# Transformer block: causal self-attention, cross-attention and a gated feed-forward network

A Trainium2 kernel in Tile, and a series of changes to it. Each change is traced through the code, then its result is given.

The kernel cuts the tokens of two batches into five chunks and takes each through causal self-attention, cross-attention and a five-matrix feed-forward network. A first part runs chunk 0's attention while `survey` checks whether the feed-forward weights fit in bf16, and a runtime `tc.If` then selects `feed_forward_exact` or `feed_forward`. In either branch `beside` interleaves the attention of later chunks (the work) with the feed-forward of earlier ones (the filler): each work step yields a credit, and the filler is advanced while its summed cost is below the credit. `in_order` chains the instructions of PE, DVE and ACT into the order in which the code emits them, while Tile supplies the waits and gives tiles their slots. PSUM has three banks of tag "f", four scores banks and one output bank, and the weight slices stream through the four buffers of tag "wf".

## The inputs

The reference program's inputs, by name, type and shape:

~~~text
x: float32 [2, 1024, 256]
ctx_1024: float32 [2, 77, 256]
mask_SxS2_bf1: bool [1024, 77]
L0_attn_w_qkv: float32 [256, 768]
L0_attn_w_proj: float32 [256, 256]
L0_xattn_Wq: float32 [256, 256]
L0_xattn_bq: float32 [256]
L0_xattn_Wk: float32 [256, 256]
L0_xattn_bk: float32 [256]
L0_xattn_Wv: float32 [256, 256]
L0_xattn_bv: float32 [256]
L0_xattn_Wo: float32 [256, 256]
L0_xattn_bo: float32 [256]
L0_ffn_w1_w: float32 [1024, 256]
L0_ffn_w1_s: float32 [1024]
L0_ffn_w2_w: float32 [1024, 256]
L0_ffn_w2_s: float32 [1024]
L0_ffn_h1_w: float32 [1024, 1024]
L0_ffn_h1_s: float32 [1024]
L0_ffn_h2_w: float32 [1024, 1024]
L0_ffn_h2_s: float32 [1024]
L0_ffn_w3_w: float32 [256, 1024]
L0_ffn_w3_s: float32 [256]
~~~

## The kernel

This version passes the check below.

~~~python
from contextlib import ExitStack, contextmanager
from types import SimpleNamespace
import concourse.bass as bass
import concourse.tile as tile
from concourse import mybir
from concourse._compat import with_exitstack
from concourse.masks import make_causal_mask, make_identity
F32 = mybir.dt.float32
BF16 = mybir.dt.bfloat16
U8 = mybir.dt.uint8
U16 = mybir.dt.uint16
I32 = mybir.dt.int32
AF = mybir.ActivationFunctionType
ALU = mybir.AluOpType
AX = mybir.AxisListType
PSUM = bass.MemoryType.PSUM
P = 128
B, T, C, L = 2, 1024, 256, 77
H, D = 16, 16
NG = 4
DV = D + 1
NT = T // P
KC = C // P
FF = 1024
FC = FF // P
KT = 4
KB = KT * P
CHUNKS = ((0, 0, 2), (0, 2, 2), (1, 0, 4), (0, 4, 4), (1, 4, 4))
SLICE = 1024
N12, NH, N3 = FC // 2, FC, 2
NEG = -3.0e38
EPS = 1e-5
@with_exitstack
def kernel_body(ctx: ExitStack, tc: tile.TileContext, a: dict, out: bass.AP):
    nc = tc.nc
    def pool(name, bufs=1, side="left", **kw):
        return ctx.enter_context(tc.tile_pool(name=name, bufs=bufs, side=side, **kw))
    const = pool("const")
    xpool = pool("x")
    wself = pool("wself")
    wcross = pool("wcross")
    keys = pool("keys")
    queries = pool("queries")
    pl = SimpleNamespace()
    @contextmanager
    def part():
        with ExitStack() as mine:
            for name, bufs in (("small", 4), ("work", 2), ("probs", 2)):
                setattr(pl, name, mine.enter_context(tc.tile_pool(name=name, bufs=bufs)))
            for name, bufs in (("ps_u", 1), ("ps_o", 1), ("ps_f", 3)):
                setattr(pl, name, mine.enter_context(tc.tile_pool(name=name, bufs=bufs, space=PSUM)))
            yield mine
    def behind(ins, other, reason):
        tc.add_manual_dep(
            ins,
            other.name,
            mybir.DependencyInfo(mybir.DependencyClass.NoSync, mybir.DependencyReason.DATA),
            reason=reason,
        )
    class Engine:
        strict = False
        def __init__(self, engine):
            self.engine, self.last = engine, None
        def __getattr__(self, name):
            def emit(*args, **kw):
                ins = getattr(self.engine, name)(*args, **kw).ins
                if self.strict and self.last is not None:
                    behind(ins, self.last, "the order of the program")
                self.last = ins
                return ins
            return emit
    pe, dve, act = (Engine(e) for e in (nc.tensor, nc.vector, nc.scalar))
    matmul, filling = pe.matmul, pe.matmul
    @contextmanager
    def in_order():
        for e in (pe, dve, act):
            e.last = None
        Engine.strict = True
        yield
        Engine.strict = False
    def tiled(calls):
        first = None
        for args, kw in calls:
            if first is None or Engine.strict:
                first = matmul(*args, **kw)
                continue
            with tc.high_priority():
                behind(matmul(*args, **kw), first, "one set")
    def bank(name="pm"):
        return pl.ps_f.tile([P, 512], F32, tag="f", name=name)
    def scores_bank(name="su"):
        return [pl.ps_u.tile([P, 2, 512], F32, tag=f"u{i}", name=name) for i in range(2)]
    ident = const.tile([P, P], F32, name="ident")
    make_identity(nc, ident)
    ident_h = const.tile([P, P], BF16, name="ident_h")
    make_identity(nc, ident_h)
    causal = const.tile([P, P], BF16, name="causal")
    make_causal_mask(nc, causal, mask_val=NEG)
    minus_half = const.tile([P, 4], F32, name="minus_half")
    nc.gpsimd.memset(minus_half, -0.5)
    residual = [xpool.tile([P, C], F32, name=f"x_{i}", tag=f"x_{i}") for i in range(3 * KT)]
    xs = {}
    for n, (b, t0, nt) in enumerate(CHUNKS):
        for i in range(nt):
            xs[b, t0 + i] = residual[(0, 2, 4, 8, 0)[n] + i]
    def load_x(b, t):
        nc.sync.dma_start(xs[b, t], a["x"][b, t * P : (t + 1) * P, :])
    load_x(0, 0)
    wqkv = wself.tile([P, KC, 3 * C], F32, name="wqkv")
    nc.scalar.dma_start(wqkv, a["w_qkv"].rearrange("(k p) n -> p k n", p=P))
    rope = wself.tile([P, 2, NT, 2, D], F32, name="rope")
    nc.sync.dma_start(rope, a["rope"])
    for t in range(1, KT):
        load_x(0, t)
    wproj = wself.tile([P, KC, C], F32, name="wproj")
    nc.sync.dma_start(wproj, a["w_proj"].rearrange("(k p) n -> p k n", p=P))
    qk_pads = []
    for i in range(2):
        pad = wself.tile([P, 2, H, 32], F32, name=f"qk_pad{i}")
        nc.gpsimd.memset(pad, 0.0)
        nc.gpsimd.memset(pad[:, 1, :, D : D + 1], -1.0)
        qk_pads.append(pad)
    m_pad, mx_pad = (wself.tile([P, H, 32], F32, name=name) for name in ("m_pad", "mx_pad"))
    for pad in (m_pad, mx_pad):
        nc.gpsimd.memset(pad, 0.0)
    wq = wcross.tile([P, KC, NG, P], F32, name="wq")
    wo = wcross.tile([P, KC, C], F32, name="wo")
    bq = wcross.tile([P, NG], F32, name="bq")
    bk = wcross.tile([P, NG], F32, name="bk")
    bo = wcross.tile([1, C], F32, name="bo")
    ones = wcross.tile([1, P], F32, name="ones")
    nc.gpsimd.memset(ones, 1.0)
    maskq = wcross.tile([P, NT, L], BF16, name="maskq")
    maskk = wcross.tile([P, T], BF16, name="maskk")
    nc.gpsimd.memset(maskk, NEG)
    sc = wcross.tile([P, 4, FC], F32, name="sc")
    s3 = wcross.tile([P, C], F32, name="s3")
    kx = [wcross.tile([P, NG, P], F32, name=f"kx_{b}") for b in range(B)]
    vx = [wcross.tile([P, H * DV + 16], F32, name=f"vx_{b}") for b in range(B)]
    def values_of(v, h):
        return v[..., h * DV : h * DV + 32]
    def heads_of(v):
        return v[..., : H * DV].rearrange("p (h d) -> p h d", h=H)
    def cross_keys():
        with ExitStack() as first:
            wkv = first.enter_context(tc.tile_pool(name="wkv", bufs=1))
            ctx_sb = wkv.tile([L, B, C], F32, name="ctx_sb")
            nc.sync.dma_start(ctx_sb, a["ctx"].rearrange("b l c -> l b c"))
            wk = wkv.tile([P, KC, NG, P], F32, name="wk")
            nc.sync.dma_start(wk, a["wkT"].rearrange("(k p) (g n) -> p k g n", p=P, g=NG))
            wv = wkv.tile([P, KC, C], F32, name="wv")
            nc.sync.dma_start(wv, a["wvT"].rearrange("(k p) n -> p k n", p=P))
            bv = wkv.tile([1, C], F32, name="bv")
            for w, name in ((bk, "bk"), (bv, "bv"), (bq, "bq"), (bo, "bo")):
                nc.sync.dma_start(w, a[name])
            mask_u8 = wkv.tile([P, NT, L], U8, name="mask_u8")
            nc.sync.dma_start(mask_u8, a["mask"].rearrange("(t p) l -> p t l", p=P))
            maskT_u8 = wkv.tile([L, T], U8, name="maskT_u8")
            nc.sync.dma_start(maskT_u8, a["maskT"])
            nc.sync.dma_start(wq, a["wqT"].rearrange("(k p) (g n) -> p k g n", p=P, g=NG))
            nc.sync.dma_start(wo, a["woT"].rearrange("(k p) n -> p k n", p=P))
            dve.tensor_scalar(maskq, mask_u8, 1.0, -NEG, ALU.subtract, ALU.mult)
            dve.tensor_scalar(maskk[:L], maskT_u8, 1.0, -NEG, ALU.subtract, ALU.mult)
            dve.tensor_scalar(bq, bq, 0.25, None, ALU.mult)
            for b in range(B):
                ct = wkv.tile([P, KC, L], F32, name=f"ctxT_{b}")
                pt = bank("pt")
                for k in range(KC):
                    pe.transpose(pt[:, k * L : (k + 1) * L], ctx_sb[:, b, k * P : (k + 1) * P], ident[:L, :L])
                dve.tensor_copy(ct, pt[:, : KC * L].rearrange("p (k l) -> p k l", k=KC))
                yield 1
                nc.gpsimd.memset(kx[b], 0.0)
                pm = bank()
                for g in range(NG):
                    for k in range(KC):
                        matmul(
                            pm[:, g * P : g * P + L], wk[:, k, g, :], ct[:, k, :], start=(k == 0), stop=(k == KC - 1)
                        )
                for g in range(NG):
                    act.activation(kx[b][:, g, :L], pm[:, g * P : g * P + L], AF.Identity, bias=bk[:, g : g + 1])
                yield 1
                nc.gpsimd.memset(vx[b], 1.0)
                pm = bank()
                for k in range(KC):
                    matmul(pm[:L, :C], ct[:, k, :], wv[:, k, :], start=(k == 0), stop=False)
                matmul(pm[:L, :C], ones[:, :L], bv, start=False, stop=True)
                act.copy(heads_of(vx[b])[:L, :, :D], pm[:L, :C].rearrange("p (h d) -> p h d", h=H))
                yield 1
    def add_residual(xt, ps, mv):
        dve.tensor_tensor(xt, ps, xt, ALU.add)
        stats = pl.small.tile([P, 6], F32, tag="stats", name="stats")
        dve.bn_stats(stats, xt)
        dve.bn_aggr(mv, stats)
    def normalize(tiles, mv):
        rstd = pl.small.tile([P, len(tiles)], F32, tag="rstd", name="rstd")
        nc.gpsimd.tensor_scalar(rstd, mv[:, :, 1], EPS, None, ALU.add)
        nc.gpsimd.tensor_tensor(rstd, rstd, minus_half[:, : len(tiles)], ALU.pow)
        for i, xt in enumerate(tiles):
            dve.tensor_scalar(xt, xt, mv[:, i, 0:1], rstd[:, i : i + 1], ALU.subtract, ALU.mult)
    def transposed_tokens(b, t0, n, name="xTc"):
        xT = pl.work.tile([P, KC, n * P], F32, tag=name, name=name, bufs=1)
        for k in range(KC):
            pt = bank("pt")
            for i in range(n):
                pe.transpose(pt[:, i * P : (i + 1) * P], xs[b, t0 + i][:, k * P : (k + 1) * P], ident)
            dve.tensor_copy(xT[:, k, :], pt[:, : n * P])
            yield 0.12 * n
        return xT
    def skewed(n, *stages):
        for t in range(n + len(stages) - 1):
            for s, stage in enumerate(stages):
                if 0 <= t - s < n:
                    yield stage(t - s)
    def turned_maxima(pad):
        pt = bank("pt")
        for g in range(NG):
            pe.transpose(pt[:, g * P : (g + 1) * P], pad[:, 4 * g : 4 * g + 4, :].rearrange("p h d -> p (h d)"), ident)
        return pt
    def add_maxima(pt, q, cols):
        dve.tensor_tensor(q[:, :, cols], pt.rearrange("p (g n) -> p g n", g=NG), q[:, :, cols], ALU.add)
    def finish(b, t0, n, osb, w, bias):
        ys, yTs = {}, {}
        mv = pl.small.tile([P, n, 2], F32, tag="mv", name="mv")
        def divided(i):
            pt = bank("pt")
            for g in range(NG):
                pe.transpose(pt[:, g * P : (g + 1) * P], osb[:, g, i * P : (i + 1) * P], ident)
            pov = pt.rearrange("p (h d) -> p h d", h=H)
            rec = pl.small.tile([P, H, 1], F32, tag="rec", name="rec")
            dve.reciprocal(rec, pov[:, :, D : D + 1])
            ys[i] = pl.work.tile([P, C], F32, tag="y", name="y")
            dve.tensor_tensor(
                ys[i].rearrange("p (h d) -> p h d", h=H), pov[:, :, :D], rec.to_broadcast([P, H, D]), ALU.mult
            )
            return 0.5
        def turned(i):
            pt = bank("pt")
            for k in range(KC):
                pe.transpose(pt[:, k * P : (k + 1) * P], ys[i][:, k * P : (k + 1) * P], ident)
            yTs[i] = pl.work.tile([P, KC, P], F32, tag="yT", name="yT")
            act.copy(yTs[i], pt[:, : KC * P].rearrange("p (k n) -> p k n", k=KC))
            return 0.4
        def projected(i):
            pm = bank()
            for k in range(KC):
                matmul(pm[:, :C], yTs[i][:, k, :], w[:, k, :], start=(k == 0), stop=(bias is None and k == KC - 1))
            if bias is not None:
                matmul(pm[:, :C], ones, bias, start=False, stop=True)
            add_residual(xs[b, t0 + i], pm[:, :C], mv[:, i, :])
            return 0.4
        yield from skewed(n, divided, turned, projected)
        normalize([xs[b, t0 + i] for i in range(n)], mv)
        yield 3
    kTs = [keys.tile([P, NG, KB], F32, name=f"kT{i}") for i in range(3)]
    vs = [keys.tile([P, KT, H * DV + 16], F32, name=f"v{i}") for i in range(3)]
    for t in vs:
        nc.gpsimd.memset(t, 1.0)
    kT, v = ({(0, 0): t[0], (1, 0): t[1], (0, 1): t[2], (1, 1): t[2]} for t in (kTs, vs))
    qs = [queries.tile([P, NG, KB], F32, name=f"q{i}") for i in range(2)]
    turn = [0]
    def sooner_first():
        x = turn[0]
        return 2 * x, 2 * x + 1, 2 - 2 * x, 3 - 2 * x
    def exponentials(su, cols):
        n = cols.stop - cols.start
        halves = [pl.probs.tile([P, 2, n], F32, tag=f"pr{i}", name=f"pr{i}") for i in range(2)]
        turn[0] = 1 - turn[0]
        x, y = turn[0], 1 - turn[0]
        dve.tensor_copy(halves[y], su[y][:, :, cols])
        act.activation(halves[x], su[x][:, :, cols], AF.Exp)
        act.activation(halves[y], halves[y], AF.Exp)
        return halves
    def largest(to, su, groups, r):
        first, other = (t[:, :, : groups * r].rearrange("p j (g r) -> p j g r", g=groups) for t in su)
        if not Engine.strict:
            aside = pl.probs.tile([P, 2, KB], F32, tag="pr1", name="aside")[:, :, : groups * r]
            aside = aside.rearrange("p j (g r) -> p j g r", g=groups)
            act.copy(aside, other)
            other = aside
        dve.tensor_reduce(to[:, :2], first, AX.X, ALU.max)
        dve.tensor_reduce(to[:, 2:], other, AX.X, ALU.max)
    starving = [True]
    phase = [""]
    def project(b, t0, n, q):
        kb = t0 // KT
        half = D // 2
        xTs = {}
        def turned_tokens(i):
            pt = bank("pt")
            for k in range(KC):
                pe.transpose(pt[:, k * P : (k + 1) * P], xs[b, t0 + i][:, k * P : (k + 1) * P], ident)
            xTs[i] = pl.work.tile([P, KC, P], F32, tag="xT", name="xT")
            act.copy(xTs[i], pt[:, : KC * P].rearrange("p (k n) -> p k n", k=KC))
            return 0.3
        def queries_and_keys(i):
            t, pad = t0 + i, qk_pads[i % 2]
            pq = bank("pq")
            for k in range(KC):
                matmul(pq, xTs[i][:, k, :], wqkv[:, k, : 2 * C], start=(k == 0), stop=(k == KC - 1))
            qk4 = pq.rearrange("p (s h d) -> p s h d", s=2, h=H)
            turned = pl.work.tile([P, 2, H, D], F32, tag="turned", name="turned", bufs=1)
            for lo, hi in ((0, half), (half, 0)):
                dve.tensor_tensor(
                    turned[:, :, :, lo : lo + half],
                    qk4[:, :, :, hi : hi + half],
                    rope[:, 1, t, :, lo : lo + half].unsqueeze(2).to_broadcast([P, 2, H, half]),
                    ALU.mult,
                )
            dve.tensor_tensor(
                pad[:, :, :, :D], qk4, rope[:, 0, t].unsqueeze(2).to_broadcast([P, 2, H, D]), ALU.mult
            )
            add = nc.gpsimd if b or t0 else dve
            add.tensor_tensor(pad[:, :, :, :D], pad[:, :, :, :D], turned, ALU.add)
            return 0.3
        def its_values(i):
            pv = bank("pv")
            for k in range(KC):
                matmul(pv[:, :C], xTs[i][:, k, :], wqkv[:, k, 2 * C :], start=(k == 0), stop=(k == KC - 1))
            act.copy(heads_of(v[b, kb][:, (t0 + i) % KT])[:, :, :D], pv[:, :C].rearrange("p (h d) -> p h d", h=H))
            return 0.3
        def padded(s):
            def of_tile(i):
                pt = bank("pt")
                for g in range(NG):
                    pe.transpose(
                        pt[:, g * P : (g + 1) * P],
                        qk_pads[i % 2][:, s, 4 * g : 4 * g + 4, :].rearrange("p h d -> p (h d)"),
                        ident,
                    )
                pt = pt.rearrange("p (g n) -> p g n", g=NG)
                if s:
                    at = (t0 + i) % KT
                    act.copy(kT[b, kb][:, :, at * P : (at + 1) * P], pt)
                else:
                    dve.tensor_copy(q[:, :, i * P : (i + 1) * P], pt)
                return 0.3
            return of_tile
        def both(*stages):
            return lambda i: sum(stage(i) for stage in stages)
        yield from skewed(n, turned_tokens, both(queries_and_keys, its_values), both(padded(0), padded(1)))
    def spans_of(t):
        kb, i = divmod(t, KT)
        spans = [(kk, 0, KB) for kk in range(kb)]
        if i:
            spans.append((kb, 0, i * P))
        return spans + [(kb, i * P, (i + 1) * P)]
    def maxima(b, t0, n, q):
        late = None
        for i in range(n):
            cols = slice(i * P, (i + 1) * P)
            spans = spans_of(t0 + i)
            part = pl.small.tile([P, len(spans), NG, 4], F32, tag="part", name="part")
            for m, (kk, c0, c1) in enumerate(spans):
                diagonal = m == len(spans) - 1
                r = c1 - c0
                gs = 512 // r
                for g0 in range(0, NG, gs):
                    gm = min(gs, NG - g0)
                    su = scores_bank()
                    calls = []
                    if diagonal:
                        for j in range(4):
                            to = su[j // 2][:, j % 2, :].rearrange("p (g n) -> p g n", g=NG)
                            mask = causal.unsqueeze(1).to_broadcast([P, NG, P])
                            calls.append(((to, ident_h, mask), dict(start=True, stop=False)))
                    for gi in range(gm):
                        for j in range(4):
                            rows = slice(32 * j, 32 * j + 32)
                            calls.append(
                                (
                                    (
                                        su[j // 2][:, j % 2, gi * r : (gi + 1) * r],
                                        q[rows, g0 + gi, cols],
                                        kT[b, kk][rows, g0 + gi, c0:c1],
                                    ),
                                    dict(start=not diagonal, stop=(not diagonal or gi == gm - 1)),
                                )
                            )
                    tiled(calls)
                    turned = turned_maxima(m_pad) if late else None
                    largest(part[:, m, g0 : g0 + gm, :].rearrange("p g j -> p j g"), su, gm, r)
                    if late:
                        add_maxima(turned, q, late)
                        late = None
                    phase[0] = "maxima"
                    yield (1.6 if starving[0] else 2.6) * gm * r / KB
            dve.tensor_reduce(m_pad[:, :, D], part.rearrange("p n g j -> p (g j) n"), AX.X, ALU.max)
            late = cols
            phase[0] = "maxima"
            yield 0.3 if i < n - 1 else 1.6
        add_maxima(turned_maxima(m_pad), q, late)
        yield 1.2
    def weights_and_values(n, steps, q, fill):
        late, po = None, [None]
        def weigh(g, first, last, pr, heads, q0):
            if first:
                po[0] = pl.ps_o.tile([P, n * P], F32, tag="o", name="po")
            tiled(
                ((po[0][32 * j : 32 * j + 32, q0:], heads(j), pr[j // 2][:, j % 2]), dict(start=first, stop=last))
                for j in range(4)
            )
            if last:
                dve.tensor_copy(q[:, g, :], po[0])
        for g, first, last, scores, weights, heads, q0 in steps:
            su = scores_bank()
            tiled(scores(su))
            pr = weights(su)
            if late:
                weigh(*late)
            late = (g, first, last, pr, heads, q0)
            phase[0] = "values"
            yield fill * (n * P - q0) / KB
        weigh(*late)
        phase[0] = ""
        yield 0.8
    def values(b, t0, n, q):
        nk = t0 + n
        def step(g, k):
            q0 = max(0, k - t0) * P
            at = k % KT
            def scores(su):
                for j in sooner_first():
                    rows = slice(32 * j, 32 * j + 32)
                    key = kT[b, k // KT][rows, g, at * P : (at + 1) * P]
                    yield (su[j // 2][:, j % 2, q0 : n * P], key, q[rows, g, q0:]), dict(start=True, stop=True)
            def weights(su):
                pr = exponentials(su, slice(q0, n * P))
                if k >= t0:
                    for half in (pr[turn[0]], pr[1 - turn[0]]):
                        nc.gpsimd.affine_select(
                            out=half[:, :, :P],
                            in_=half[:, :, :P],
                            compare_op=ALU.is_ge,
                            fill=0.0,
                            base=0,
                            pattern=[[0, 2], [1, P]],
                            channel_multiplier=-1,
                        )
                return pr
            def heads(j):
                return values_of(v[b, k // KT][:, at], 4 * g + j)
            return g, k == 0, k == nk - 1, scores, weights, heads, q0
        yield from weights_and_values(n, [step(g, k) for g in range(NG) for k in range(nk)], q, 0.0)
    def cross(b, t0, n, qx):
        x1T = yield from transposed_tokens(b, t0, n)
        for g in range(NG):
            pm = bank()
            for k in range(KC):
                matmul(pm[:, : n * P], wq[:, k, g, :], x1T[:, k, :], start=(k == 0), stop=(k == KC - 1))
            act.activation(qx[:, g, :], pm[:, : n * P], AF.Identity, bias=bq[:, g : g + 1], scale=0.25)
            yield 0.2
        late = None
        for i in range(n):
            cols = slice(i * P, (i + 1) * P)
            su = scores_bank()
            calls = []
            for j in range(4):
                to = su[j // 2][:, j % 2, : NG * L].rearrange("p (g l) -> p g l", g=NG)
                mask = maskq[:, t0 + i, :].unsqueeze(1).to_broadcast([P, NG, L])
                calls.append(((to, ident_h, mask), dict(start=True, stop=False)))
            for g in range(NG):
                for j in range(4):
                    rows = slice(32 * j, 32 * j + 32)
                    calls.append(
                        (
                            (su[j // 2][:, j % 2, g * L : (g + 1) * L], qx[rows, g, cols], kx[b][rows, g, :L]),
                            dict(start=False, stop=(g == NG - 1)),
                        )
                    )
            tiled(calls)
            turned = turned_maxima(mx_pad) if late else None
            top = pl.small.tile([P, NG, 4], F32, tag="top", name="top")
            largest(top.rearrange("p g j -> p j g"), su, NG, L)
            if late:
                add_maxima(turned, qx, late)
            dve.tensor_scalar(mx_pad[:, :, D], top.rearrange("p g j -> p (g j)"), NEG / 3, None, ALU.max)
            late = cols
            phase[0] = "maxima"
            yield 1.6
        add_maxima(turned_maxima(mx_pad), qx, late)
        yield 0.8
        def step(g):
            def scores(su):
                mask = maskk[:, t0 * P : (t0 + n) * P]
                for j in sooner_first():
                    yield (su[j // 2][:, j % 2, : n * P], ident_h, mask), dict(start=True, stop=False)
                for j in sooner_first():
                    rows = slice(32 * j, 32 * j + 32)
                    yield (su[j // 2][:, j % 2, : n * P], kx[b][rows, g, :], qx[rows, g, :]), dict(start=False, stop=True)
            def weights(su):
                return exponentials(su, slice(0, n * P))
            return g, True, True, scores, weights, lambda j: values_of(vx[b], 4 * g + j), 0
        yield from weights_and_values(n, [step(g) for g in range(NG)], qx, 0.4)
        yield from finish(b, t0, n, qx, wo, bo)
    def slices_of(w, dtype):
        for i in range(N12 + 2 * NH + N3):
            t = pl.wffn.tile([P, SLICE], dtype, tag="wf", name="wf")
            nc.sync.dma_start(t, w[i])
            yield t
    def gated(pg, pu, hid, f):
        gate = pl.acts.tile(list(pg.shape), F32, tag="gate", name="gate", bufs=2)
        act.activation(gate, pg, AF.Silu, scale=sc[:, 0, f : f + 1])
        dve.scalar_tensor_tensor(hid[:, f, :], pu, sc[:, 1, f : f + 1], gate, ALU.mult, ALU.mult)
    deferred = []
    def later(steps, do):
        if not attending[0]:
            do()
            return
        deferred.append([steps, do])
    def stepped():
        for entry in deferred:
            entry[0] -= 1
        extra = 0.0
        while deferred and deferred[0][0] <= 0:
            extra += deferred.pop(0)[1]() or 0.0
        return extra
    attending = [False]
    def evicted(pf, nxt, s, f):
        if phase[0] == "maxima":
            act.activation(nxt[:, f, :], pf, AF.Identity, scale=sc[:, s, f : f + 1])
        else:
            dve.tensor_scalar(nxt[:, f, :], pf, sc[:, s, f : f + 1], None, ALU.mult)
    def hidden(pf, nxt, s, f, alone):
        if alone:
            act.activation(nxt[:, f, :], pf, AF.Gelu, scale=sc[:, s, f : f + 1])
            return
        dve.tensor_scalar(nxt[:, f, :], pf, sc[:, s, f : f + 1], None, ALU.mult)
        if f % 4 == 3:
            act.activation(nxt[:, f - 3 : f + 1, :], nxt[:, f - 3 : f + 1, :], AF.Gelu)
    def summed(pf, xt, mv):
        o = pl.acts.tile([P, C], F32, tag="o", name="o")
        dve.tensor_tensor(o, pf[:, :C], s3, ALU.mult)
        add_residual(xt, o, mv)
    def written(b, t0, n, mv):
        normalize([xs[b, t0 + i] for i in range(n)], mv)
        for i in range(n):
            nc.sync.dma_start(out[b, (t0 + i) * P : (t0 + i + 1) * P, :], xs[b, t0 + i])
        written_out.add((b, t0))
    def feed_forward(b, t0, n, alone):
        slices = slices_of(a["wf"], F32)
        x2T = yield from transposed_tokens(b, t0, n, "x2T")
        hid = pl.acts.tile([P, FC, n * P], F32, tag="hid", name="hid")
        for f in range(FC):
            if f % 2 == 0:
                w = next(slices).rearrange("p (f s k n) -> p f s k n", f=2, s=2, k=KC)
            pg, pu = (bank(name)[:, : n * P] for name in ("pg", "pu"))
            for s, ps in ((0, pg), (1, pu)):
                for k in range(KC):
                    filling(ps, w[:, f % 2, s, k, :], x2T[:, k, :], start=(k == 0), stop=(k == KC - 1))
                if s:
                    gated(pg, pu, hid, f)
                yield 0.43 * n
        for s in (2, 3):
            nxt = pl.acts.tile([P, FC, n * P], F32, tag="hid" if s == 3 else "mid", name="nxt")
            for f in range(FC):
                w = next(slices).rearrange("p (k n) -> p k n", k=FC)
                pf = bank("pf")[:, : n * P]
                for k in range(FC):
                    filling(pf, w[:, k, :], hid[:, k, :], start=(k == 0), stop=(k == FC - 1))
                    if k % 2:
                        yield 0.43 * n
                hidden(pf, nxt, s, f, alone)
            hid = nxt
        w3 = [next(slices).rearrange("p (k n) -> p k n", n=C) for _ in range(N3)]
        per = FC // N3
        mv = pl.small.tile([P, n, 2], F32, tag="mv", name="mv")
        for i in range(n):
            pf = bank("pf")
            for k in range(FC):
                filling(
                    pf[:, :C],
                    hid[:, k, i * P : (i + 1) * P],
                    w3[k // per][:, k % per, :],
                    start=(k == 0),
                    stop=(k == FC - 1),
                )
            summed(pf, xs[b, t0 + i], mv[:, i, :])
            yield 3.44
        written(b, t0, n, mv)
    def word_halves(x):
        both = x.bitcast(BF16).rearrange("p k (n two) -> p k n two", two=2)
        return both[..., 1], both[..., 0]
    def planes_of(x, mid):
        upper, lower = word_halves(x)
        return upper, mid, lower
    def split(x, mid, k, spare=False):
        upper, lower = word_halves(x)
        left = pl.acts.tile([P, 1, x.shape[-1]], F32, tag="left", name="left", bufs=2)
        sub = nc.gpsimd if spare else dve
        sub.tensor_tensor(left[:, 0, :], x[:, k, :], upper[:, k, :], ALU.subtract)
        left_upper = word_halves(left)[0][:, 0, :]
        if phase[0] == "values":
            nc.gpsimd.tensor_copy(mid[:, k, :], left_upper)
            dve.tensor_tensor(lower[:, k, :], left[:, 0, :], left_upper, ALU.subtract)
        else:
            act.copy(mid[:, k, :], left_upper)
            nc.gpsimd.tensor_tensor(lower[:, k, :], left[:, 0, :], left_upper, ALU.subtract)
    def planes_summed(sums, K, step, early):
        runs = [[(p, k) for k in range(early) for p in range(3)]] if early else []
        if len(sums) > 1:
            runs += [[(p, k) for k in range(early, K)] for p in range(3)]
        else:
            runs += [[(p, k) for k in range(early, K) for p in range(3)]]
        for r, products in enumerate(runs):
            while deferred and early and r == 1:
                yield None
            for ps, operands in sums:
                for m, (p, k) in enumerate(products):
                    filling(
                        ps,
                        *operands(p, k),
                        start=(r == 0 and m == 0),
                        stop=(r == len(runs) - 1 and m == len(products) - 1),
                    )
                    if m % 2:
                        yield 2 * step
    prepared, through, behind_gate = {}, set(), []
    def prepare(b, t0, n):
        x2T = yield from transposed_tokens(b, t0, n, "x2T")
        xmid = pl.acts.tile([P, KC, n * P], BF16, tag="xmid", name="xmid")
        for k in range(KC):
            split(x2T, xmid, k)
        prepared[b, t0] = planes_of(x2T, xmid)
        yield 1.5
    def feed_forward_exact(b, t0, n, alone):
        slices = slices_of(wh, BF16)
        N = n * P
        step = 0.215 * n / KT
        if (b, t0) not in prepared:
            yield from prepare(b, t0, n)
        planes = prepared[b, t0]
        def layer(name):
            x = pl.acts.tile([P, FC, N], F32, tag=name, name=name)
            mid = pl.acts.tile([P, FC, N], BF16, tag=name + "m", name=name + "m")
            return x, mid
        def batch(x, mid, f0):
            def activated():
                act.activation(x[:, f0 : f0 + 4, :], x[:, f0 : f0 + 4, :], AF.Gelu)
                return 2.7 if phase[0] == "values" else 0.0
            def in_parts(f):
                def do():
                    split(x, mid, f)
                    split(x, mid, f + 1)
                return do
            if phase[0] == "maxima":
                activated()
                wait = 1
            else:
                later(1, activated)
                wait = 2
            later(wait, in_parts(f0))
            later(wait + (phase[0] == "maxima"), in_parts(f0 + 2))
        def weighted_by(w, planes):
            return lambda p, k: (w[:, k, :], planes[p][:, k, :])
        hid, mid = layer("hid")
        for f in range(FC):
            if f % 2 == 0:
                w = next(slices).rearrange("p (f s k n) -> p f s k n", f=2, s=2, k=KC)
            pg, pu = (bank(name)[:, :N] for name in ("pg", "pu"))
            sums = [(ps, weighted_by(w[:, f % 2, s], planes)) for s, ps in ((0, pg), (1, pu))]
            for group in [sums] if f == 0 else [[x] for x in sums]:
                yield from planes_summed(group, KC, step, 0)
            gated(pg, pu, hid, f)
            if f:
                split(hid, mid, f - 1, phase[0] == "maxima")
            if f == 1 and behind_gate:
                behind_gate.pop()()
        split(hid, mid, FC - 1)
        through.add((b, t0))
        early = 6
        for s in (2, 3):
            planes = planes_of(hid, mid)
            nxt, nmid = layer("hid" if s == 3 else "mid")
            for f0 in (0, 2, 3, 4, 5, 6, 7):
                fs = (0, 1) if f0 == 0 else (f0,)
                sums = []
                for f in fs:
                    w = next(slices).rearrange("p (k n) -> p k n", k=FC)
                    sums.append((bank("pf")[:, :N], weighted_by(w, planes)))
                yield from planes_summed(sums, FC, step, early if f0 == 0 else 0)
                for f, (pf, _) in zip(fs, sums):
                    if alone:
                        hidden(pf, nxt, s, f, alone)
                        split(nxt, nmid, f)
                        continue
                    evicted(pf, nxt, s, f)
                    if f % 4 == 3:
                        batch(nxt, nmid, f - 3)
            early = 6 if alone else 4
            hid, mid = nxt, nmid
        planes = planes_of(hid, mid)
        w3 = [next(slices).rearrange("p (k n) -> p k n", n=C) for _ in range(N3)]
        per = FC // N3
        mv = pl.small.tile([P, n, 2], F32, tag="mv", name="mv")
        def of_tokens(i):
            cols = slice(i * P, (i + 1) * P)
            return lambda p, k: (planes[p][:, k, cols], w3[k // per][:, k % per, :])
        for i0 in (0, *range(2, n)):
            tiles = (0, 1) if i0 == 0 else (i0,)
            sums = [(bank("pf")[:, :C], of_tokens(i)) for i in tiles]
            yield from planes_summed(sums, FC, 0.107, early if i0 == 0 else 0)
            for i, (pf, _) in zip(tiles, sums):
                summed(pf, xs[b, t0 + i], mv[:, i, :])
        if alone:
            written(b, t0, n, mv)
        else:
            behind_gate.append(lambda: written(b, t0, n, mv))
    def survey(flag):
        with ExitStack() as first:
            raw = first.enter_context(tc.tile_pool(name="raw", bufs=3))
            seen = raw.tile([P, N12 + 2 * NH + N3], F32, name="seen", bufs=1)
            for i in range(N12 + 2 * NH + N3):
                w = raw.tile([P, SLICE], F32, tag="w", name="w")
                nc.sync.dma_start(w, a["wf"][i])
                low = w.bitcast(U16).rearrange("p (n two) -> p n two", two=2)[..., 0]
                nc.vector.tensor_reduce(seen[:, i : i + 1], low, AX.X, ALU.max)
                h = raw.tile([P, SLICE], BF16, tag="h", name="h")
                nc.scalar.copy(h, w.bitcast(BF16).rearrange("p (n two) -> p n two", two=2)[..., 1])
                nc.sync.dma_start(wh[i], h)
                yield 1
            most = raw.tile([P, 1], F32, name="most", bufs=1)
            nc.vector.tensor_reduce(most, seen, AX.X, ALU.max)
            pm = bank()
            matmul(pm[:1, :1], most, all_ones, start=True, stop=True)
            nc.vector.tensor_scalar(flag, pm[:1, :1], 0.0, None, ALU.is_gt)
            yield 1
    def chain(*parts):
        for g in parts:
            yield from g
    def together(*streams):
        live = [[g, pace, 0.0] for g, pace in streams]
        while live:
            s = min(live, key=lambda s: s[2] / s[1])
            try:
                step = next(s[0])
                s[2] += step
                yield step
            except StopIteration:
                live.remove(s)
    def beside(work, filler):
        attending[0] = True
        credit = 0.0
        for step in work:
            credit += step + stepped()
            while credit > 0:
                took = next(filler, None)
                starving[0] = took is None
                credit -= took or credit
            yield step
        attending[0] = starving[0] = False
        while deferred:
            stepped()
        yield from filler
    def run(g):
        for _ in g:
            pass
    attended, written_out, exactly = set(), set(), [False]
    def queries_of(n):
        return qs[n % 2][:, :, : CHUNKS[n][2] * P]
    def start(n):
        yield from project(*CHUNKS[n], queries_of(n))
    def top(n):
        yield from maxima(*CHUNKS[n], queries_of(n))
    def load(n):
        b, t0, nt = CHUNKS[n]
        for t in range(t0, t0 + nt):
            load_x(b, t)
    def weighted(n):
        if n == 3:
            assert {(0, 0), (0, 2)} <= written_out
            load(4)
        yield from values(*CHUNKS[n], queries_of(n))
    def rest(n):
        yield from finish(*CHUNKS[n], queries_of(n), wproj, None)
        yield from cross(*CHUNKS[n], queries_of(n))
        if exactly[0] and CHUNKS[n - 1][:2] in through:
            yield from prepare(*CHUNKS[n])
        attended.add(n)
    def fed(n, forward):
        while n not in attended:
            yield None
        yield from forward(*CHUNKS[n], n == len(CHUNKS) - 1)
    def attention():
        for n in (2, 3):
            load(n)
        for i, name in enumerate(("w1_s", "w2_s", "h1_s", "h2_s")):
            nc.sync.dma_start(sc[:, i, :], a[name])
        nc.sync.dma_start(s3, a["w3_s"].partition_broadcast(P))
        yield from together((rest(0), 1.0), (start(1), 0.2))
    wh = ctx.enter_context(tc.tile_pool(name="wh", bufs=1, space=bass.MemoryType.DRAM)).tile(
        [N12 + 2 * NH + N3, P, SLICE], BF16, name="wh"
    )
    flag = wcross.tile([1, 1], I32, name="flag")
    all_ones = const.tile([P, 1], F32, name="all_ones")
    nc.gpsimd.memset(all_ones, 1.0)
    with part():
        run(start(0))
        run(together((chain(top(0), weighted(0), cross_keys(), attention()), 1.0), (survey(flag), 0.8)))
    other_weights = nc.values_load(flag, min_val=0, max_val=1)
    def beside_each_other(forward, wbufs):
        starving[0] = True
        attended.clear()
        attended.add(0)
        written_out.clear()
        exactly[0] = forward is feed_forward_exact
        with part() as mine, in_order():
            pl.wffn = mine.enter_context(tc.tile_pool(name="wffn", bufs=wbufs))
            pl.acts = mine.enter_context(tc.tile_pool(name="acts", bufs=1))
            last = len(CHUNKS) - 1
            parts = [top(1)]
            for n in range(1, last):
                parts += [weighted(n), together((rest(n), 1.0), (chain(start(n + 1), top(n + 1)), 0.6))]
            parts += [weighted(last), rest(last)]
            run(beside(chain(*parts), chain(*(fed(n, forward) for n in range(last + 1)))))
    with tc.If(other_weights == 0) as exact:
        beside_each_other(feed_forward_exact, 4)
    with exact.Else():
        beside_each_other(feed_forward, 4)
def _rope_tables():
    import numpy as np
    half = D // 2
    theta = (1.0 / np.float32(10000.0) ** (np.arange(half, dtype=np.float32) / np.float32(half))).astype(np.float32)
    freqs = np.arange(T, dtype=np.float32)[:, None] * theta[None, :]
    cos = np.repeat(np.cos(freqs), 2, axis=-1)
    sin = np.repeat(np.sin(freqs), 2, axis=-1)
    sin[:, :half] *= -1.0
    both = np.stack([cos, sin]).astype(np.float32).reshape(2, NT, P, D).transpose(2, 0, 1, 3)
    scale = np.float32(D ** (-0.5))
    return np.stack([both * scale, both], axis=3)
def _padded_heads(w, after=0.0):
    import numpy as np
    w = w.reshape(*w.shape[:-1], H, D)
    padded = np.zeros((*w.shape[:-1], 32), w.dtype)
    padded[..., :D] = w
    padded[..., D] = after
    return padded.reshape(*w.shape[:-2], H * 32)
def _slices(i):
    import numpy as np
    def tiles(w):
        w = w.reshape(w.shape[0] // P, P, w.shape[1] // P, P)
        return w.transpose(0, 3, 2, 1)
    w12 = np.stack([tiles(i["L0_ffn_w1_w"]), tiles(i["L0_ffn_w2_w"])], axis=2)
    w12 = w12.reshape(N12, 2, P, 2 * KC * P).transpose(0, 2, 1, 3).reshape(N12, P, SLICE)
    h = [tiles(i[f"L0_ffn_{n}_w"]).reshape(NH, P, SLICE) for n in ("h1", "h2")]
    w3 = i["L0_ffn_w3_w"].T.reshape(N3, FC // N3, P, C).transpose(0, 2, 1, 3).reshape(N3, P, SLICE)
    return np.concatenate([w12, *h, w3])
def kernel(**inputs):
    import numpy as np
    import concourse.bacc as bacc
    from concourse.bass_utils import run_bass_kernel_spmd
    i = {k: np.asarray(v) for k, v in inputs.items()}
    given = {
        "x": i["x"],
        "ctx": i["ctx_1024"],
        "mask": i["mask_SxS2_bf1"].view(np.uint8),
        "maskT": i["mask_SxS2_bf1"].view(np.uint8).T,
        "rope": _rope_tables(),
        "w_qkv": i["L0_attn_w_qkv"],
        "w_proj": i["L0_attn_w_proj"],
        "wqT": _padded_heads(i["L0_xattn_Wq"].T),
        "wkT": _padded_heads(i["L0_xattn_Wk"].T),
        "wvT": i["L0_xattn_Wv"].T,
        "woT": i["L0_xattn_Wo"].T,
        "bq": _padded_heads(i["L0_xattn_bq"]).reshape(NG, P).T,
        "bk": _padded_heads(i["L0_xattn_bk"], -1.0).reshape(NG, P).T,
        "bv": i["L0_xattn_bv"].reshape(1, C),
        "bo": i["L0_xattn_bo"].reshape(1, C),
        "wf": _slices(i),
        "w1_s": i["L0_ffn_w1_s"].reshape(FC, P).T,
        "w2_s": i["L0_ffn_w2_s"].reshape(FC, P).T,
        "h1_s": i["L0_ffn_h1_s"].reshape(FC, P).T,
        "h2_s": i["L0_ffn_h2_s"].reshape(FC, P).T,
        "w3_s": i["L0_ffn_w3_s"],
    }
    nc = bacc.Bacc("TRN2", target_bir_lowering=False, num_devices=1)
    arrays, aps = {}, {}
    for name, v in given.items():
        v = np.ascontiguousarray(v)
        arrays[f"in_{name}_dram"] = v
        aps[name] = nc.dram_tensor(
            f"in_{name}_dram", v.shape, mybir.dt.from_np(v.dtype), kind="ExternalInput"
        ).ap()
    out = nc.dram_tensor("out_0_dram", (B, T, C), F32, kind="ExternalOutput").ap()
    with tile.TileContext(nc) as tc:
        kernel_body(tc, aps, out)
    r = run_bass_kernel_spmd(nc, [arrays], core_ids=[0])
    return r.results[0]["out_0_dram"]
~~~

## The check

Each version is built for the chip and then run in the instruction-level simulator with its race detector on. The run must end, and the outputs must be finite and agree with the reference within bounds. A version can fail by a data race (a PSUM bank conflict among them), a semaphore race, a deadlock, NaN or inf, wrong values, a read of memory that it has not written, or a refusal by the build. The simulator fills memory that was never written with NaN and refuses most reads of bytes that still belong to an earlier tile. Tile gives a tile its slot at its first write; tiles of one tag take their slots in the order in which the code first writes them, while other ready work may be reordered; a deadlock over slots is found when the kernel is built.

## Change 1, to the kernel above

~~~diff
--- before.py
+++ after.py
@@ -272,7 +272,7 @@
         return halves
     def largest(to, su, groups, r):
         first, other = (t[:, :, : groups * r].rearrange("p j (g r) -> p j g r", g=groups) for t in su)
-        if not Engine.strict:
+        if starving[0]:
             aside = pl.probs.tile([P, 2, KB], F32, tag="pr1", name="aside")[:, :, : groups * r]
             aside = aside.rearrange("p j (g r) -> p j g r", g=groups)
             act.copy(aside, other)
@@ -538,7 +538,7 @@
         written_out.add((b, t0))
     def feed_forward(b, t0, n, alone):
         slices = slices_of(a["wf"], F32)
-        x2T = yield from transposed_tokens(b, t0, n, "x2T")
+        x2T = yield from transposed_tokens(b, t0, n)
         hid = pl.acts.tile([P, FC, n * P], F32, tag="hid", name="hid")
         for f in range(FC):
             if f % 2 == 0:
~~~

The change makes `largest` take its `aside` copy when `starving[0]` is set instead of outside strict order, and lets `x2T` in `feed_forward` use the single-buffer tag `xTc`. Two things are to be checked: whether an `aside` under strict order always gets a `pr1` slot that no later instruction must free, and whether every reader of one `xTc` tile precedes the next one's first write in program order.

`largest` fills `aside` by `act.copy(aside, other)` and reads it at once, so it leaves no reader for later. The other `pr1` tiles come from `exponentials`, and `weights_and_values` keeps back one of them in `late`. At any `largest`, in either stream of `together`, at most that tile still has readers to come. `probs` has two slots, and all that frees the second stands earlier.

In the Else branch chunk 1's `feed_forward` starts when the work has yielded 76.16, and its last two matmuls on `x2T` come past 89.54. `cross` on chunk 2 first writes `xTc` at 89.28, so f = 7, s = 1 is emitted just after that write. On PE only the transposes into `pt` stand between. `pg`, `pt` and `pu` fill the three banks of tag "f", `x1T` is not read, and the matmuls run and free the slot. Chunk 0's last reads come past 13.38, before `cross` on chunk 1 writes at 30.3, and chunk 2's past 179.08, before `cross` on chunk 3 writes at 195.14; `cross` on chunk 4 ends its reads by 297.2, before chunk 3 starts at 304.64.

Verdict: it passes the check.

Result: the version passed the check.

## Change 2, on top of change 1

~~~diff
--- before.py
+++ after.py
@@ -401,7 +401,7 @@
             )
             if last:
                 dve.tensor_copy(q[:, g, :], po[0])
-        for g, first, last, scores, weights, heads, q0 in steps:
+        for m, (g, first, last, scores, weights, heads, q0) in enumerate(steps):
             su = scores_bank()
             tiled(scores(su))
             pr = weights(su)
@@ -409,7 +409,7 @@
                 weigh(*late)
             late = (g, first, last, pr, heads, q0)
             phase[0] = "values"
-            yield fill * (n * P - q0) / KB
+            yield m % 2 * 2 * fill
         weigh(*late)
         phase[0] = ""
         yield 0.8
@@ -440,7 +440,7 @@
             def heads(j):
                 return values_of(v[b, k // KT][:, at], 4 * g + j)
             return g, k == 0, k == nk - 1, scores, weights, heads, q0
-        yield from weights_and_values(n, [step(g, k) for g in range(NG) for k in range(nk)], q, 0.0)
+        yield from weights_and_values(n, [step(g, k) for g in range(NG) for k in range(nk)], q, 0.43)
     def cross(b, t0, n, qx):
         x1T = yield from transposed_tokens(b, t0, n)
         for g in range(NG):
~~~

The change gives self-attention's `values` a fill of 0.43 and makes `weights_and_values` yield twice the fill on every second step, whatever the width. Two things are to be checked: whether `feed_forward`'s last reads of its `xTc` tile are emitted before `cross` first writes the next, and whether deferred batches have split the first `early` slices before `planes_summed` reads them.

With 0.86 on every odd step, `values` yields 6.88 on chunks 1 and 2 and 13.76 on chunks 3 and 4. In the Else branch `cross` first writes `xTc` on chunks 1 to 4 when the work stands at 37.18, 103.84, 223.46 and 337.68. `feed_forward` costs 38.08 per tile, so chunks 0 to 3 start at 0, 76.16, 152.32 and 304.64. Their last reads are emitted once the work passes 13.38, 89.54, 179.08 and 331.4, each below the write that follows, and each start lies past the `cross` before it.

In the exact branch `split(hid, mid, FC - 1)` precedes the sums with `early = 6`. Where `early` is 4, `batch(nxt, nmid, f - 3)` queues slices 0 to 3 after f = 3, and the second `stepped()` has run all its entries. Until then the filler can spend 3 in the current step and 3 + 2.7 in the next, 8.7. The sums of f = 4 to 7 cost 48 × 0.215 = 10.32 for two tiles, so the splits come first.

Verdict: it passes the check.

Result: the version passed the check.

## Change 3, on top of change 2

~~~diff
--- before.py
+++ after.py
@@ -409,7 +409,7 @@
                 weigh(*late)
             late = (g, first, last, pr, heads, q0)
             phase[0] = "values"
-            yield m % 2 * 2 * fill
+            yield fill * (n * P - q0) / KB
         weigh(*late)
         phase[0] = ""
         yield 0.8
~~~

The change makes `weights_and_values` yield its fill on every step again, scaled by the columns left, with the 0.43 for `values` kept. Two things are to be checked: whether `written_out` holds both early chunks when `weighted(3)` asserts it, and whether the new pacing places all of `feed_forward`'s matmuls on its `xTc` tile ahead of the next `cross` write to that tag.

At `weighted(3)` the work has yielded 188.05 where the filler never waits. In the Else branch chunks 0 and 1 cost 4 × 38.08 = 152.32, so `written` has run for both. `feed_forward_exact` reaches chunk 1's write after about 125, and its `yield None` rounds lose under 35. The assert holds.

In the Else branch `top(4)` ends at 305.09, and chunk 3's `feed_forward` starts past 304.64. `values` adds 11.98 and `finish` 8.2, so `cross` on chunk 4 first writes `xTc` at 325.27. The filler has emitted f = 0 to 5, up to 326.24. Both copies into `x1T` bring the work to 326.23, so the query matmuls of g = 0 are emitted ahead of f = 6.

PE is chained in that order. The copy into `x1T` needs the one `xTc` slot; the slot needs the `x2T` matmuls of f = 6 and 7; these stand behind g = 0, which reads `x1T` and needs the copy. The slice of f = 6 and the next three fill the four `wf` slots, so the fifth DMA waits too.

Verdict: it deadlocks.

Result: the version deadlocked.

~~~text
DeadlockException: Deadlock detected!
Tile xTc_15001 (needed by I-15007, InstTensorCopy from kernel.py::66) is waiting for a slot of tag 'xTc' (without tag= or offset=, a tile's tag is its name) of pool 'work' (bufs=1); all of that tag's slots are held by xTc_14315.
Tile wf_15395 (needed by I-15396, InstDMACopy from kernel.py::498) is waiting for a slot of tag 'wf' (without tag= or offset=, a tile's tag is its name) of pool 'wffn' (bufs=4); all of that tag's slots are held by wf_15018, wf_15173, wf_15335, wf_15383.
If the tiles on a line above must be live at the same time, raise bufs= for their tag or give some of them another tag.
  line 884, in kernel: with tile.TileContext(nc) as tc:
~~~

## Change 4, on top of change 2

~~~diff
--- before.py
+++ after.py
@@ -273,7 +273,7 @@
     def largest(to, su, groups, r):
         first, other = (t[:, :, : groups * r].rearrange("p j (g r) -> p j g r", g=groups) for t in su)
         if starving[0]:
-            aside = pl.probs.tile([P, 2, KB], F32, tag="pr1", name="aside")[:, :, : groups * r]
+            aside = pl.probs.tile([P, 2, KB], F32, tag="aside", name="aside", bufs=1)[:, :, : groups * r]
             aside = aside.rearrange("p j (g r) -> p j g r", g=groups)
             act.copy(aside, other)
             other = aside
@@ -383,7 +383,7 @@
                         add_maxima(turned, q, late)
                         late = None
                     phase[0] = "maxima"
-                    yield (1.6 if starving[0] else 2.6) * gm * r / KB
+                    yield (1.6 if starving[0] else 2.2) * gm * r / KB
             dve.tensor_reduce(m_pad[:, :, D], part.rearrange("p n g j -> p (g j) n"), AX.X, ALU.max)
             late = cols
             phase[0] = "maxima"
@@ -440,7 +440,7 @@
             def heads(j):
                 return values_of(v[b, k // KT][:, at], 4 * g + j)
             return g, k == 0, k == nk - 1, scores, weights, heads, q0
-        yield from weights_and_values(n, [step(g, k) for g in range(NG) for k in range(nk)], q, 0.43)
+        yield from weights_and_values(n, [step(g, k) for g in range(NG) for k in range(nk)], q, 0.43 * (nk > KT))
     def cross(b, t0, n, qx):
         x1T = yield from transposed_tokens(b, t0, n)
         for g in range(NG):
@@ -538,7 +538,7 @@
         written_out.add((b, t0))
     def feed_forward(b, t0, n, alone):
         slices = slices_of(a["wf"], F32)
-        x2T = yield from transposed_tokens(b, t0, n)
+        x2T = yield from transposed_tokens(b, t0, n, "x2T")
         hid = pl.acts.tile([P, FC, n * P], F32, tag="hid", name="hid")
         for f in range(FC):
             if f % 2 == 0:
~~~

The change gives `aside` its own one-buffer tag, returns `feed_forward` to tag `x2T`, lowers the `maxima` yield to 2.2 and fills `values` only where `nk > KT`. Two things are to be checked: whether the `probs` pool with the added tag fits in SBUF beside the other pools of each branch, and whether `written_out` holds both early chunks when `weighted(3)` asserts it.

`aside` is `[P, 2, KB]` in F32, 4 KiB per partition, and the first `largest` of `top(1)` takes it in each branch, since `starving[0]` is set there. The lasting pools hold about 106.75 KiB: const 1.1, x 12, wself 22, wcross 18.2, keys 37.5, queries 16. In the exact branch `small` adds 1.6, `work` 16, `probs` 16 + 4 and `wffn` 8, together 152.4.

The Trainium skill's page "SBUF — State Buffer" gives about 208 KiB usable on trn2, which leaves 55.6. `acts` asks for `hid` and `mid` at 16 each, `hidm` and `midm` at 8 each, `gate` and `left` at 4 each, `xmid` 2 and `o` 1: 59 KiB. It has no room.

At `weighted(3)` the work stands at 164.74 without waits. `feed_forward_exact` reaches chunk 1's write after about 125, and its `yield None` rounds lose under 30, so the assert holds. The exact branch's `acts` pool cannot be placed, and the build refuses it.

Verdict: the build refuses it.

Result: the version was refused by the build.

~~~text
ValueError: Not enough space for pool "acts" with 59 kb per partition, max_allocated=0 in MemoryType.SB. There was 55.46875 kb per partition left
  Pool allocated at kernel.py:808
  line 885, in kernel: kernel_body(tc, aps, out)
~~~

## Change 5, on top of change 1

~~~diff
--- before.py
+++ after.py
@@ -401,7 +401,7 @@
             )
             if last:
                 dve.tensor_copy(q[:, g, :], po[0])
-        for g, first, last, scores, weights, heads, q0 in steps:
+        for m, (g, first, last, scores, weights, heads, q0) in enumerate(steps):
             su = scores_bank()
             tiled(scores(su))
             pr = weights(su)
@@ -440,7 +440,7 @@
             def heads(j):
                 return values_of(v[b, k // KT][:, at], 4 * g + j)
             return g, k == 0, k == nk - 1, scores, weights, heads, q0
-        yield from weights_and_values(n, [step(g, k) for g in range(NG) for k in range(nk)], q, 0.0)
+        yield from weights_and_values(n, [step(g, k) for g in range(NG) for k in range(nk)], q, 0.43 * (nk > KT))
     def cross(b, t0, n, qx):
         x1T = yield from transposed_tokens(b, t0, n)
         for g in range(NG):
~~~

The change gives `values` a fill of 0.43 where `nk > KT`, still scaled by width, and adds an index `m` that nothing reads. Two things are to be checked: whether `feed_forward` has emitted every read of its `xTc` tile before `cross` first writes another, and whether the deferred splits of `batch` are emitted before `planes_summed` reads those slices.

In the Else branch chunk 3's `feed_forward` starts once the work passes 304.64, and its last reads of `x2T` need more than 331.4. The fill gives 11.18 on chunks 3 and 4 and nothing on 1 and 2. So `top(4)` ends at 297.78, `weighted(4)` at 309.76, and `cross` on chunk 4 first writes `xTc` at 317.96. The filler has then emitted f = 0 to 3, up to 319.36. Both copies and the query matmuls of g = 0 and g = 1 bring the work to 319.32, so f = 4 comes only after g = 2.

The copy into `x1T` waits for the single `xTc` slot, held by `x2T` until f = 4 to 7 have read it. Those matmuls stand on PE behind query matmuls that read `x1T`, which wait for the copy. The slices from f = 4 on fill the four `wf` slots, and the next DMA waits.

The splits of `batch` are in place: two `stepped()` calls emit them within 8.7 of filler, while f = 4 to 7 cost at least 10.32.

Verdict: it deadlocks.

Result: the version deadlocked.

~~~text
DeadlockException: Deadlock detected!
Tile xTc_14981 (needed by I-14987, InstTensorCopy from kernel.py::66) is waiting for a slot of tag 'xTc' (without tag= or offset=, a tile's tag is its name) of pool 'work' (bufs=1); all of that tag's slots are held by xTc_14617.
Tile wf_15383 (needed by I-15384, InstDMACopy from kernel.py::498) is waiting for a slot of tag 'wf' (without tag= or offset=, a tile's tag is its name) of pool 'wffn' (bufs=4); all of that tag's slots are held by wf_15006, wf_15158, wf_15331, wf_15371.
If the tiles on a line above must be live at the same time, raise bufs= for their tag or give some of them another tag.
  line 884, in kernel: with tile.TileContext(nc) as tc:
~~~

## Change 6, on top of change 2

~~~diff
--- before.py
+++ after.py
@@ -440,7 +440,7 @@
             def heads(j):
                 return values_of(v[b, k // KT][:, at], 4 * g + j)
             return g, k == 0, k == nk - 1, scores, weights, heads, q0
-        yield from weights_and_values(n, [step(g, k) for g in range(NG) for k in range(nk)], q, 0.43)
+        yield from weights_and_values(n, [step(g, k) for g in range(NG) for k in range(nk)], q, 0.43 * (nk > KT))
     def cross(b, t0, n, qx):
         x1T = yield from transposed_tokens(b, t0, n)
         for g in range(NG):
~~~

The change limits the 0.43 fill of `values` to chunks with `nk > KT`, so that the earlier chunks yield zero there. Two things are to be checked: whether the filler advances enough for `written_out` to satisfy the assert in `weighted(3)`, and whether no `xTc` tile of `feed_forward` still has readers to come when `x1T` in `cross` is first written.

At `weighted(3)` the work has yielded 181.54 where the filler never waits. The Else filler has both early chunks written past 2 × 76.16 = 152.32. `feed_forward_exact` reaches chunk 1's write after about 125 and loses under 35 to `yield None`. The assert holds.

In the Else branch `top(4)` ends at 301.16, `weighted(4)` adds 13.76 + 0.8 and `finish` 8.2, so `cross` on chunk 4 first writes `xTc` at 323.92. Chunk 3's `feed_forward`, begun past 304.64, has emitted f = 0 to 4 and half of f = 5, up to 324.52. After the second copy, at 324.88, the other half of f = 5 follows and PE can run it. That takes the filler to 326.24, while the query matmuls of g = 0 to 3 bring the work only to 325.68. So f = 6 and 7 come behind all four.

The copies wait for the `xTc` slot, the slot for the reads of `x2T` in f = 6 and 7, these on PE for the query matmuls, and those for the copies. The slices from f = 6 on fill the four `wf` slots.

Verdict: it deadlocks.

Result: the version deadlocked.

~~~text
DeadlockException: Deadlock detected!
Tile xTc_15000 (needed by I-15006, InstTensorCopy from kernel.py::66) is waiting for a slot of tag 'xTc' (without tag= or offset=, a tile's tag is its name) of pool 'work' (bufs=1); all of that tag's slots are held by xTc_14476.
Tile wf_15399 (needed by I-15400, InstDMACopy from kernel.py::498) is waiting for a slot of tag 'wf' (without tag= or offset=, a tile's tag is its name) of pool 'wffn' (bufs=4); all of that tag's slots are held by wf_15060, wf_15219, wf_15360, wf_15387.
If the tiles on a line above must be live at the same time, raise bufs= for their tag or give some of them another tag.
  line 884, in kernel: with tile.TileContext(nc) as tc:
~~~

## Change 7, on top of change 1

~~~diff
--- before.py
+++ after.py
@@ -401,7 +401,7 @@
             )
             if last:
                 dve.tensor_copy(q[:, g, :], po[0])
-        for g, first, last, scores, weights, heads, q0 in steps:
+        for m, (g, first, last, scores, weights, heads, q0) in enumerate(steps):
             su = scores_bank()
             tiled(scores(su))
             pr = weights(su)
@@ -440,7 +440,7 @@
             def heads(j):
                 return values_of(v[b, k // KT][:, at], 4 * g + j)
             return g, k == 0, k == nk - 1, scores, weights, heads, q0
-        yield from weights_and_values(n, [step(g, k) for g in range(NG) for k in range(nk)], q, 0.0)
+        yield from weights_and_values(n, [step(g, k) for g in range(NG) for k in range(nk)], q, 0.43 * (nk > KT))
     def cross(b, t0, n, qx):
         x1T = yield from transposed_tokens(b, t0, n)
         for g in range(NG):
@@ -538,7 +538,7 @@
         written_out.add((b, t0))
     def feed_forward(b, t0, n, alone):
         slices = slices_of(a["wf"], F32)
-        x2T = yield from transposed_tokens(b, t0, n)
+        x2T = yield from transposed_tokens(b, t0, n, "x2T")
         hid = pl.acts.tile([P, FC, n * P], F32, tag="hid", name="hid")
         for f in range(FC):
             if f % 2 == 0:
~~~

The change fills `values` with 0.43 where `nk > KT`, adds an unread index `m`, and gives `x2T` in `feed_forward` its own tag again. Two things are to be checked: whether an `aside` taken under strict order while `starving[0]` is set can always get its `pr1` slot, and whether the first `early` slices are split before `planes_summed` reads them under the new pacing.

Under strict order `starving[0]` is set at the first `largest` of `top(1)` and after a `yield None` of the filler. There `act.copy(aside, other)` needs one of two `pr1` slots. A tile from `exponentials` is read by `weigh` one step later, through `late`, so at any yield at most one such tile has reads to come. Each `aside` is consumed by `dve.tensor_reduce(to[:, 2:], other, AX.X, ALU.max)` before its stream yields. Everything that frees the second slot is therefore emitted earlier, also when `cross` and `maxima` alternate in `together`.

In the exact branch the first layer splits all eight slices directly, so `early = 6` finds them. With `early = 4`, slices 0 to 3 are queued after f = 3 and emitted by the second `stepped()`. No work step yields more than 3, and `activated` adds 2.7 once, so credit for at most 8.7 of filler comes first. The sums of f = 4 to 7 cost 10.32 on two tiles and 20.64 on four, and the splits precede the read.

Verdict: it passes the check.

Result: the version passed the check.

## Change 8, on top of change 2

~~~diff
--- before.py
+++ after.py
@@ -272,7 +272,7 @@
         return halves
     def largest(to, su, groups, r):
         first, other = (t[:, :, : groups * r].rearrange("p j (g r) -> p j g r", g=groups) for t in su)
-        if starving[0]:
+        if not Engine.strict:
             aside = pl.probs.tile([P, 2, KB], F32, tag="pr1", name="aside")[:, :, : groups * r]
             aside = aside.rearrange("p j (g r) -> p j g r", g=groups)
             act.copy(aside, other)
@@ -383,7 +383,7 @@
                         add_maxima(turned, q, late)
                         late = None
                     phase[0] = "maxima"
-                    yield (1.6 if starving[0] else 2.6) * gm * r / KB
+                    yield (1.6 if starving[0] else 2.2) * gm * r / KB
             dve.tensor_reduce(m_pad[:, :, D], part.rearrange("p n g j -> p (g j) n"), AX.X, ALU.max)
             late = cols
             phase[0] = "maxima"
@@ -440,7 +440,7 @@
             def heads(j):
                 return values_of(v[b, k // KT][:, at], 4 * g + j)
             return g, k == 0, k == nk - 1, scores, weights, heads, q0
-        yield from weights_and_values(n, [step(g, k) for g in range(NG) for k in range(nk)], q, 0.43)
+        yield from weights_and_values(n, [step(g, k) for g in range(NG) for k in range(nk)], q, 0.43 * (nk > KT))
     def cross(b, t0, n, qx):
         x1T = yield from transposed_tokens(b, t0, n)
         for g in range(NG):
~~~

The change returns `largest` to the `Engine.strict` test, lowers the `maxima` yield to 2.2 and fills `values` only where `nk > KT`. Two things are to be checked: whether `x2T` of `feed_forward` and `x1T` of `cross` never need the one `xTc` slot at once under strict order, and whether `written_out` holds both early chunks when `weighted(3)` asserts it.

In the Else branch `top(1)` yields 17.9, and with no fill on chunks 1 and 2 the work stands at 70.08 after `weighted(2)`. `finish` adds 8.2 and `project` of chunk 3 adds 5.4, so `cross` on chunk 2 first writes `xTc` at 83.68. Chunk 1's `feed_forward`, begun past 76.16, has emitted f = 0 to 3 and the `pg` half of f = 4, up to 84.38. After the second copy into `x1T`, at 84.64, the `pu` half follows, and then `project` emits its last tile's transposes.

The three banks of tag "f" now hold two `pt` of `cross` and `pu`. DVE must empty all three, in strict order from the first copy into `x1T`. That copy waits for the `xTc` slot, the slot for f = 5 to 7 to read `x2T`, and these stand on PE behind the `project` transposes, which wait for a bank. The slices from f = 4 on fill the four `wf` slots.

The assert holds: `weighted(3)` comes at 164.74 without waits, against 152.32 for the Else filler and about 125, plus under 30 lost, for the exact one.

Verdict: it deadlocks.

Result: the version deadlocked.

~~~text
DeadlockException: Deadlock detected!
Tile wf_11824 (needed by I-11825, InstDMACopy from kernel.py::498) is waiting for a slot of tag 'wf' (without tag= or offset=, a tile's tag is its name) of pool 'wffn' (bufs=4); all of that tag's slots are held by wf_11573, wf_11660, wf_11722, wf_11774.
Tile xTc_11579 (needed by I-11585, InstTensorCopy from kernel.py::66) is waiting for a slot of tag 'xTc' (without tag= or offset=, a tile's tag is its name) of pool 'work' (bufs=1); all of that tag's slots are held by xTc_11437.
Tile pt_11597 (needed by I-11598, InstMatmult from kernel.py::66) is waiting for a slot of tag 'f' of pool 'ps_f' (bufs=3); all of that tag's slots are held by pt_11580, pt_11586, pu_11576.
If the tiles on a line above must be live at the same time, raise bufs= for their tag or give some of them another tag.
[cut]
~~~

## Change 9, on top of change 7

~~~diff
--- before.py
+++ after.py
@@ -272,7 +272,7 @@
         return halves
     def largest(to, su, groups, r):
         first, other = (t[:, :, : groups * r].rearrange("p j (g r) -> p j g r", g=groups) for t in su)
-        if starving[0]:
+        if not Engine.strict:
             aside = pl.probs.tile([P, 2, KB], F32, tag="pr1", name="aside")[:, :, : groups * r]
             aside = aside.rearrange("p j (g r) -> p j g r", g=groups)
             act.copy(aside, other)
@@ -383,7 +383,7 @@
                         add_maxima(turned, q, late)
                         late = None
                     phase[0] = "maxima"
-                    yield (1.6 if starving[0] else 2.6) * gm * r / KB
+                    yield (1.6 if starving[0] else 2.2) * gm * r / KB
             dve.tensor_reduce(m_pad[:, :, D], part.rearrange("p n g j -> p (g j) n"), AX.X, ALU.max)
             late = cols
             phase[0] = "maxima"
@@ -409,7 +409,7 @@
                 weigh(*late)
             late = (g, first, last, pr, heads, q0)
             phase[0] = "values"
-            yield fill * (n * P - q0) / KB
+            yield m % 2 * 2 * fill
         weigh(*late)
         phase[0] = ""
         yield 0.8
~~~

The change returns `largest` to the `Engine.strict` test, lowers the `maxima` yield to 2.2, and makes `weights_and_values` yield twice its fill on odd steps. Two things are to be checked: whether the slower filler still puts both early chunks in `written_out` before the assert in `weighted(3)`, and whether deferred batches have split the first `early` slices before `planes_summed` reads them.

Before `weighted(3)` the work yields 17.9 in `top(1)`, 0.8, 50.58 beside `rest(1)`, 0.8 and 94.66 beside `rest(2)`: 164.74 where the filler never waits. In the Else branch two chunks of two tiles cost 2 × 76.16 = 152.32, so both `written` calls are past. In the exact branch a two-tile chunk costs 58.7, and chunk 1 is written at f = 1 of chunk 2, about 125 in all. Four waits on `deferred` lose at most two steps each, under 30 together. If the filler idles until `rest(2)` ends, more than 30 of `top(3)` is left for the 5.16 still needed. The assert holds.

`early = 6` reads `hid` after `split(hid, mid, FC - 1)`. For `early = 4`, slices 0 to 3 enter `deferred` after f = 3 and leave it by the second `stepped()`. The doubled yield is 0.86 and the largest step 3, so the filler has credit for at most 3 + 3 + 2.7 = 8.7 before that. The sums of f = 4 to 7 cost at least 10.32, and the splits are emitted first.

Verdict: it passes the check.

Result: the version passed the check.

## Change 10, on top of change 2

~~~diff
--- before.py
+++ after.py
@@ -383,7 +383,7 @@
                         add_maxima(turned, q, late)
                         late = None
                     phase[0] = "maxima"
-                    yield (1.6 if starving[0] else 2.6) * gm * r / KB
+                    yield (1.6 if starving[0] else 2.2) * gm * r / KB
             dve.tensor_reduce(m_pad[:, :, D], part.rearrange("p n g j -> p (g j) n"), AX.X, ALU.max)
             late = cols
             phase[0] = "maxima"
@@ -440,7 +440,7 @@
             def heads(j):
                 return values_of(v[b, k // KT][:, at], 4 * g + j)
             return g, k == 0, k == nk - 1, scores, weights, heads, q0
-        yield from weights_and_values(n, [step(g, k) for g in range(NG) for k in range(nk)], q, 0.43)
+        yield from weights_and_values(n, [step(g, k) for g in range(NG) for k in range(nk)], q, 0.43 * (nk > KT))
     def cross(b, t0, n, qx):
         x1T = yield from transposed_tokens(b, t0, n)
         for g in range(NG):
~~~

The change lowers the non-starving `maxima` yield from 2.6 to 2.2 and limits the 0.43 fill of `values` to chunks with `nk > KT`. Two things are to be checked: whether `written_out` holds both early chunks when `weighted(3)` asserts it, and whether `feed_forward` has emitted its last read of an `xTc` tile before `cross` first writes the next.

The work before `weighted(3)` comes to 164.74 without waits: 70.08 up to `weighted(2)` and 94.66 after it. The Else filler has written chunks 0 and 1 past 152.32. `feed_forward_exact` needs about 125 and loses under 30 to `yield None`. The assert holds.

In the Else branch chunk 1's `feed_forward` starts past 76.16 and emits its last reads of `x2T` only past 89.54. `cross` on chunk 2 follows `finish`, 8.2, with 5.4 of `project` beside it, and first writes `xTc` at 83.68. The filler is then halfway through f = 4. After the second copy into `x1T` it emits the `pu` matmuls of f = 4, and `project` its last transposes.

Two `pt` tiles and `pu` occupy the three banks of tag "f", and DVE frees them only from the first copy into `x1T` onward. The copy needs the one `xTc` slot; `x2T` gives it up after f = 5 to 7; on PE these follow the `project` transposes, which need a bank. The circle is closed, and the slices from f = 4 on keep the four `wf` slots.

Verdict: it deadlocks.

Result: the version deadlocked.

~~~text
DeadlockException: Deadlock detected!
Tile wf_11834 (needed by I-11835, InstDMACopy from kernel.py::498) is waiting for a slot of tag 'wf' (without tag= or offset=, a tile's tag is its name) of pool 'wffn' (bufs=4); all of that tag's slots are held by wf_11583, wf_11670, wf_11732, wf_11784.
Tile xTc_11589 (needed by I-11595, InstTensorCopy from kernel.py::66) is waiting for a slot of tag 'xTc' (without tag= or offset=, a tile's tag is its name) of pool 'work' (bufs=1); all of that tag's slots are held by xTc_11447.
Tile pt_11607 (needed by I-11608, InstMatmult from kernel.py::66) is waiting for a slot of tag 'f' of pool 'ps_f' (bufs=3); all of that tag's slots are held by pt_11590, pt_11596, pu_11586.
If the tiles on a line above must be live at the same time, raise bufs= for their tag or give some of them another tag.
[cut]
~~~
